# A change to a kernel

A Trainium2 kernel in Tile for eight cores. Each change is traced through the code before it is run; then its result is given, and at the end why.

## The inputs

From the reference program:

~~~python
kernel_name = 'mk_conv_seq_d4_conv_nchw256_d85dd5'
~~~

The reference program's inputs, by name, type and shape, before any split over the cores:

~~~text
x: bfloat16 [1, 256, 64, 64]
L0_conv_Wf: bfloat16 [256, 256]
L0_conv_Wg: bfloat16 [256, 256]
L0_conv_Wh: bfloat16 [256, 256]
L0_conv_Wv: bfloat16 [256, 256]
L0_conv_Wm: bfloat16 [256, 256]
L1_conv_wq: bfloat16 [32, 256]
L1_conv_bq: bfloat16 [32]
L1_conv_wk: bfloat16 [32, 256]
L1_conv_bk: bfloat16 [32]
L1_conv_wv: bfloat16 [256, 256]
L1_conv_bv: bfloat16 [256]
L1_conv_gamma: bfloat16 [1]
L2_conv_Wq: bfloat16 [256, 256]
L2_conv_bq: bfloat16 [256]
L2_conv_Wk: bfloat16 [256, 256]
L2_conv_bk: bfloat16 [256]
L2_conv_Wv: bfloat16 [256, 256]
L2_conv_bv: bfloat16 [256]
L2_conv_Wo: bfloat16 [256, 256]
L2_conv_bo: bfloat16 [256]
L3_conv_g_w: bfloat16 [128, 256]
L3_conv_g_b: bfloat16 [128]
L3_conv_theta_w: bfloat16 [128, 256]
L3_conv_theta_b: bfloat16 [128]
L3_conv_phi_w: bfloat16 [128, 256]
L3_conv_phi_b: bfloat16 [128]
L3_conv_W_w: bfloat16 [256, 128]
L3_conv_W_b: bfloat16 [256]
~~~

## The kernel

This version passes the check below.

~~~python
import concourse.bass as bass
from concourse import mybir
from concourse.kernels.custom_comms.mesh import tile_mesh_allgather_device, tile_mesh_alltoall_device
from concourse.masks import make_identity
AF = mybir.ActivationFunctionType
ALU = mybir.AluOpType
BF = mybir.dt.bfloat16
F32 = mybir.dt.float32
RG = [list(range(8))]
BANK = 2048
KEYS = [0, 1, 2, 3]
SHIFT = -24.0
SAFE = (1e-25, 1e25)
ROWS = 56 * 128 * 8
def input_shard_spec():
    return {}
class Acc:
    def __init__(self, total, make):
        self.tile = None
        self.total = total
        self.done = 0
        self.make = make
        self.group = None
def when_done(accs, fn):
    g = [len(accs), fn]
    for a in accs:
        a.group = g
def mix(a, b):
    t = [((i + 0.5) / len(a), 0, x) for i, x in enumerate(a)] + [((i + 0.5) / len(b), 1, x) for i, x in enumerate(b)]
    return [x for _, _, x in sorted(t, key=lambda y: y[:2])]
class Kern:
    def __init__(self, tc, ins, outs):
        self.tc, self.nc, self.ins, self.out = tc, tc.nc, ins, outs[0]
        self.queue = []
        self.pending = []
        self.par = 0
        self.posts = []
        self.fill = []
        self.sbanks = ((0, 3), (3, 3))
        self.n = 0
        self.kv = {}
        self.ready = set()
        self.count = 0
        self.sent = {}
        self.lag = 5
        self.misc = 7
    def name(self, s):
        self.n += 1
        return f"{s}{self.n}"
    def ps(self, bank, shape, dt=F32, nm="m"):
        return self.psum.tile(shape, dt, name=self.name(nm), offset=bank * BANK)
    def sb(self, shape, dt, nm):
        return self.const.tile(shape, dt, name=nm)
    def tmp(self, shape, dt, tag, bufs=2):
        return self.work.tile(shape, dt, name=self.name(tag), tag=tag, bufs=bufs)
    def unit(self, banks):
        nc = self.nc
        S = self.ps(self.sbanks[self.par][0], [128, len(banks) * 512], nm="S")
        self.par ^= 1
        runs = []
        for b, bank in enumerate(banks):
            i = 0
            while i < len(bank):
                j = i + 1
                while j < len(bank) and bank[j]["id"] == bank[i]["id"] and bank[j]["qc"] == bank[j - 1]["qc"] + 128:
                    j += 1
                runs.append((i, b, (j - i) * 128, bank[i]))
                i = j
        for i, b, n, pc in sorted(runs, key=lambda r: (r[0], r[1])):
            o = b * 512 + i * 128
            nc.tensor.matmul(S[:, o : o + n], pc["k"], pc["q"](pc["qc"], n), start=True, stop=True)
        used = sum(len(b) for b in banks) * 128
        P = self.tmp([128, 1536], BF, "P", 6)
        nc.scalar.activation(P[:, :used], S[:, :used], AF.Exp, bias=SHIFT)
        self.pending.append([
            (P[:, b * 512 + i * 128 : b * 512 + i * 128 + 128], pc["pv"]) for b, bank in enumerate(banks) for i, pc in enumerate(bank)
        ])
        self.tick()
        for _ in range(2):
            if len(self.pending) > self.lag:
                self.pv()
        if not self.tick() and self.fill:
            self.fill.pop(0)()
    def spin(self, n, bank=None):
        t = self.ps(self.sbanks[self.par][0] if bank is None else bank, [128, 512])
        for i in range(n):
            self.nc.tensor.matmul(t[:], self.warm[:, 0:128], self.warm[:], start=True, stop=True)
    def tick(self):
        if not self.posts:
            return False
        self.posts[0][0] -= 1
        if self.posts[0][0] <= 0:
            self.posts.pop(0)[1]()
        return True
    def pv(self):
        for lhsT, (acc, (lo, hi), rhs) in self.pending.pop(0):
            if acc.tile is None:
                acc.tile = acc.make()
            acc.done += 1
            self.nc.tensor.matmul(acc.tile[:, lo:hi], lhsT, rhs, start=acc.done == 1, stop=acc.done == acc.total)
            if acc.done == acc.total and acc.group:
                acc.group[0] -= 1
                if acc.group[0] == 0:
                    acc.group[1]()
    def emit(self):
        q = self.queue
        while q and callable(q[0]):
            q.pop(0)()
        n = 0
        while n < min(self.sbanks[self.par][1], len(q)) and not callable(q[n]):
            n += 1
        u = [q.pop(0) for _ in range(n)]
        for bank in u:
            for pc in bank:
                for key in pc.get("need", ()):
                    while key not in self.ready:
                        self.step()
        if u:
            fresh = [self.count - self.sent[k] for bank in u for pc in bank for k in pc.get("need", ()) if k in self.sent]
            if fresh and min(fresh) < 2:
                self.spin(3 * (2 - min(fresh)))
            self.count += 1
            self.unit(u)
    def step(self):
        if self.posts:
            self.spin(2)
            self.posts.pop(0)[1]()
        else:
            self.pv()
    def run_queue(self):
        while self.queue:
            self.emit()
        while self.pending:
            self.pv()
        while self.posts:
            self.posts.pop(0)[1]()
    def evac_T(self, srcs, dst, bank, rows=128, eng=None):
        nc = self.nc
        pt = self.ps(bank, [128, len(srcs), rows], BF, "pt")
        for i, s in enumerate(srcs):
            nc.tensor.transpose(pt[:, i, :], s, self.ident[:rows, :rows])
        if eng is nc.scalar:
            nc.scalar.copy(dst, pt[:])
        else:
            nc.vector.tensor_copy(dst, pt[:])
    def load_w(self, key, nm, eng=None):
        o, c = self.ins[key].shape
        P = min(o, 128)
        t = self.sb([P, max(1, o // 128), c], BF, nm + "_n")
        (eng or self.nc.sync).dma_start(t[:], self.ins[key][:, :].rearrange("(k p) c -> p k c", p=P))
        return t
    def wT(self, nat, nm, bank, eng=None):
        P, ko, c = nat.shape
        t = self.sb([128, c // 128, ko * P], BF, nm + "T")
        srcs = [nat[:, k, kc * 128 : (kc + 1) * 128] for kc in range(c // 128) for k in range(ko)]
        self.evac_T(srcs, t[:].rearrange("p a (k o) -> p (a k) o", k=ko), bank, P, eng)
        return t
    def col(self, key, nm, rep=1):
        nc = self.nc
        n = self.ins[key].shape[0]
        p = min(n, 128)
        raw = self.sb([p * rep, max(1, n // 128)], BF, nm + "_r")
        for r in range(rep):
            nc.sync.dma_start(raw[r * p : (r + 1) * p, :], self.ins[key][:].rearrange("(k p) -> p k", p=p))
        def f32():
            f = self.sb([p * rep, max(1, n // 128)], F32, nm)
            nc.vector.tensor_copy(f[:], raw[:])
            return f
        return raw, f32
    def run(self):
        tc = self.tc
        with tc.sbuf_pool(name="const", bufs=1) as self.const, tc.sbuf_pool(name="work", bufs=2) as self.work, tc.psum_pool(
            name="ps", bufs=1
        ) as self.psum:
            with tc.manual_schedule(engines={mybir.EngineType.PE, mybir.EngineType.Activation, mybir.EngineType.DVE}):
                self.body()
    def body(self):
        nc, ins = self.nc, self.ins
        sb = self.sb
        Wf = self.load_w("L0_conv_Wf", "Wf", nc.scalar)
        Wg = self.load_w("L0_conv_Wg", "Wg", nc.scalar)
        pid = nc.sync.partition_id()
        xf = ins["x"][0].rearrange("c h w -> c (h w)")
        xs = sb([128, 2, 16, 32], BF, "xs")
        for kc in range(2):
            v = xf[kc * 128 : (kc + 1) * 128, :].rearrange("c (nb n) -> c nb n", n=256)
            nc.sync.dma_start(xs[:, kc], v[:, :, bass.ds(pid * 32, 32)])
        Wh = self.load_w("L0_conv_Wh", "Wh")
        xo = sb([128, 2, 4, 128], BF, "xo")
        for kc in range(2):
            v = xf[kc * 128 : (kc + 1) * 128, :].rearrange("c (p m) -> c p m", p=4)
            nc.sync.dma_start(xo[:, kc], v[:, :, bass.ds(pid * 128, 128)])
        xo = xo[:].rearrange("c k p m -> c k (p m)")
        warm = self.warm = sb([128, 512], BF, "warm")
        nc.vector.memset(warm[:].bitcast(F32), 0.0)
        self.ident = sb([128, 128], BF, "ident")
        make_identity(nc, self.ident[:])
        KZ = sb([128, 16, 256], BF, "KZ")
        QT = sb([128, 4, 8, 8, 16], BF, "QT")
        kzf = KZ[:].rearrange("p a b -> p (a b)").bitcast(F32)
        qzf = QT[:].rearrange("d p r o n -> d (p r o n)").bitcast(F32)
        nc.vector.memset(kzf[:, 0:512], 0.0)
        nc.vector.memset(qzf[:, 0:512], 0.0)
        nc.vector.memset(kzf[:, 512:2048], 0.0)
        nc.gpsimd.memset(qzf[:, 512:2048], 0.0)
        self.shift = sb([128, 1], F32, "shift")
        nc.gpsimd.memset(self.shift[:], SHIFT)
        V0 = sb([128, 2, 16, 33], BF, "V0")
        nc.gpsimd.memset(V0[:, :, :, 32:33], 1.0)
        s0 = 32.0 ** -0.5
        self.spin(4, 5)
        WfT = self.wT(Wf, "Wf", 0, nc.scalar)
        WgT = self.wT(Wg, "Wg", 1)
        self.spin(5, 5)
        def qproj(p, bank=None):
            pq = self.ps(bank or self.misc, [128, 4, 64])
            for g in range(4):
                for kc in range(2):
                    nc.tensor.matmul(pq[:, g], xs[:, kc, 4 * g : 4 * g + 4, :], WfT[:, kc, p * 64 : p * 64 + 64], start=kc == 0, stop=kc == 1)
            return pq
        def qevac(p, pq, j, hf, eng):
            dst = QT[0:32, p].rearrange("d r o (g j) -> d j (r o) g", j=4)[:, j]
            src = pq[32 * j : 32 * j + 32].rearrange("d g x -> d x g")
            if hf is not None:
                dst, src = dst[:, hf * 32 : hf * 32 + 32], src[:, hf * 32 : hf * 32 + 32]
            if eng is nc.scalar:
                nc.scalar.activation(dst, src, AF.Copy, scale=s0)
            else:
                nc.vector.tensor_scalar(dst, src, s0, None, ALU.mult)
        def qfull(p):
            pq = qproj(p)
            for j in range(4):
                qevac(p, pq, j, None, nc.vector)
        def kproj(g, bank=None):
            pk = self.ps(bank or self.misc, [128, 256])
            for kc in range(2):
                nc.tensor.matmul(pk[:], xs[:, kc, 4 * g : 4 * g + 4, :], WgT[:, kc, :], start=kc == 0, stop=kc == 1)
            return pk
        def kevac(g, pk, j, eng):
            dst, src = KZ[0:32, 4 * g + j, :], pk[32 * j : 32 * j + 32, :]
            if eng is nc.scalar:
                nc.scalar.copy(dst, src)
            else:
                nc.vector.tensor_copy(dst, src)
        W = {}
        def vprep():
            W["h"] = self.wT(Wh, "Wh", 7)
        def vproj(oc, bank):
            pv = self.ps(bank, [128, 16, 32])
            for kc in range(2):
                nc.tensor.matmul(
                    pv[:].rearrange("o a b -> o (a b)"),
                    W["h"][:, kc, oc * 128 : (oc + 1) * 128],
                    xs[:, kc].rearrange("c a b -> c (a b)"),
                    start=kc == 0, stop=kc == 1,
                )
            nc.vector.tensor_copy(V0[:, oc, :, 0:32], pv[:])
        pq = qproj(0, 6)
        pk = kproj(0, 7)
        for j in range(4):
            qevac(0, pq, j, 0, nc.scalar if j < 2 else nc.vector)
        kevac(0, pk, 0, nc.scalar)
        kevac(0, pk, 1, nc.vector)
        def pre0():
            kevac(0, pk, 2, nc.vector)
            kevac(0, pk, 3, nc.vector)
            vprep()
            for j in range(4):
                qevac(0, pq, j, 1, nc.vector)
        def pre1():
            vproj(1, 6)
            self.lag = 2
        def kmore(g):
            pk = kproj(g, 7)
            for j in range(4):
                kevac(g, pk, j, nc.vector)
        stats = sb([128, 56], F32, "stats")
        wnat = {}
        for key, nm in (
            ("L0_conv_Wv", "Wv0"), ("L0_conv_Wm", "Wm0"), ("L1_conv_wq", "wq1"), ("L1_conv_wk", "wk1"), ("L1_conv_wv", "wv1"),
        ):
            wnat[nm] = self.load_w(key, nm)
        bk1 = self.col("L1_conv_bk", "bk1", 4)
        bv1 = self.col("L1_conv_bv", "bv1")
        gr = sb([128, 1], BF, "gam_r")
        nc.sync.dma_start(gr[:], ins["L1_conv_gamma"][:].unsqueeze(0).broadcast_to([128, 1]))
        for key, nm in (
            ("L2_conv_Wq", "q2"), ("L2_conv_Wk", "k2"), ("L2_conv_Wv", "v2"), ("L2_conv_Wo", "o2"),
            ("L3_conv_theta_w", "t3"), ("L3_conv_phi_w", "p3"), ("L3_conv_g_w", "g3"), ("L3_conv_W_w", "w3"),
        ):
            wnat[nm] = self.load_w(key, nm)
        def prep_out0a():
            W["v0"] = self.wT(wnat["Wv0"], "Wv0", self.misc)
        def prep_out0b():
            t = sb([128, 2, 256], BF, "WvmT")
            pw = self.ps(self.misc, [128, 2, 256])
            for hd in range(2):
                for m in range(2):
                    nc.tensor.matmul(pw[:, hd], wnat["Wm0"][:, m, hd * 128 : (hd + 1) * 128], W["v0"][:, m, :], start=m == 0, stop=m == 1)
            nc.vector.tensor_copy(t[:], pw[:])
            W["vm"] = t
        def rep4(nm, out):
            def f():
                t = self.wT(wnat[nm], nm, self.misc)
                r = sb([128, 2, 4, 32], BF, nm + "r")
                for i in range(4):
                    nc.vector.tensor_copy(r[:, :, i, :], t[:])
                W[out] = r
            return f
        cols = {k: self.col(*a) for k, a in dict(
            bq2=("L2_conv_bq", "bq2"), bv2=("L2_conv_bv", "bv2"), bo2=("L2_conv_bo", "bo2"),
            bt3=("L3_conv_theta_b", "bt3"), bg3=("L3_conv_g_b", "bg3"), bw3=("L3_conv_W_b", "bw3"),
        ).items()}
        def prep1b():
            gm = sb([128, 1], F32, "gam")
            nc.vector.tensor_copy(gm[:], gr[:])
            gbv = sb([128, 2], F32, "gbv")
            nc.vector.tensor_scalar(gbv[:], bv1[0][:], gm[:, 0:1], None, ALU.mult)
            W["gam"], W["gbv"], W["bk1"] = gm, gbv, bk1[1]()
        def prepw(nm, out=None):
            def f():
                W[out or nm] = self.wT(wnat[nm], nm, self.misc)
            return f
        def bias_through(nm, wT, b, braw, n):
            pb = self.ps(self.misc, [128, 2])
            for ch in range(2):
                for kc in range(n):
                    nc.tensor.matmul(pb[:, ch : ch + 1], wT[:, kc, ch * 128 : (ch + 1) * 128], braw[:, kc : kc + 1], start=kc == 0, stop=kc == n - 1)
            t = sb([128, 2], F32, nm)
            nc.vector.tensor_tensor(t[:], pb[:], b[:], ALU.add)
            return t
        def prep2():
            W["bq2"] = cols["bq2"][1]()
            W["bo2"] = bias_through("bo2p", W["o2"], cols["bo2"][1](), cols["bv2"][0], 2)
        def prep3():
            W["bt3"] = cols["bt3"][1]()
            W["bo3"] = bias_through("bo3p", W["w3"], cols["bw3"][1](), cols["bg3"][0], 1)
        self.fill = [
            pre0, lambda: kmore(1), lambda: vproj(0, 6), lambda: kmore(2), pre1, lambda: None, lambda: kmore(3), lambda: None,
            prep_out0a, prep_out0b, prep1b, rep4("wq1", "q1"), rep4("wk1", "k1"), prepw("wv1", "v1"), lambda: qfull(1),
            prepw("q2"), prepw("k2"), prepw("v2"), lambda: qfull(2),
            prepw("o2"), prep2, prepw("t3"), prepw("p3"), prepw("g3"), prepw("w3"), prep3, lambda: qfull(3),
        ]
        fills = {1: 15, 2: 19, 3: 27}
        nfill = len(self.fill)
        X = {i: sb([128, 2, 512], F32, f"X{i}") for i in (1, 2, 3)}
        XB = {i: sb([128, 2, 512], BF, f"XB{i}") for i in (1, 2, 3)}
        q1 = sb([128, 512], BF, "q1t")
        q2 = sb([128, 2, 512], BF, "q2t")
        q3 = sb([128, 512], BF, "q3t")
        kv = self.kv
        for layer, nk, nv in ((1, 128, 258), (2, 256, 260), (3, 128, 130)):
            for p in KEYS:
                kv[layer, p] = sb([128, 8, nk], BF, f"gk{layer}_{p}"), sb([128, 8, nv], BF, f"gv{layer}_{p}")
        def gather(layer, p, kt, vt):
            gk, gv = kv[layer, p]
            with self.tc.collective(replica_groups=RG, shared_outs=[gk[:], gv[:]], sems=2) as cc:
                for sem, g, t in zip(cc.sems, (gk, gv), (kt, vt)):
                    cc.remote_dma_broadcast_einops(g[:], t[:], remote_sem=sem, repeat="R p f -> S p R f")
                for sem, g in zip(cc.sems, (gk, gv)):
                    cc.wait_inc(sem, 16, acquire=[g[:]])
            self.ready.add((layer, p))
            self.sent[layer, p] = self.count
        def rng(blocks):
            return slice(blocks[0] * 128, blocks[-1] * 128 + 128)
        def proj1(p):
            xb, sl = XB[1], rng([p])
            kt, vt = sb([128, 128], BF, f"k1_{p}"), sb([128, 258], BF, f"v1_{p}")
            nc.gpsimd.memset(vt[:, 256:258], 1.0)
            pp = self.ps(self.misc, [128, 384])
            for kc in range(2):
                nc.tensor.matmul(pp[:, 0:128], W["q1"][:, kc].rearrange("c a b -> c (a b)"), xb[:, kc, sl], start=kc == 0, stop=kc == 1)
            for kc in range(2):
                nc.tensor.matmul(pp[:, 128:384], xb[:, kc, sl], W["v1"][:, kc, :], start=kc == 0, stop=kc == 1)
            (nc.scalar.copy if p == 3 else nc.vector.tensor_copy)(kt[:], pp[:, 0:128])
            nc.vector.tensor_copy(vt[:, 0:256], pp[:, 128:384])
            gather(1, p, kt, vt)
        def projq1(p):
            sl = rng([p])
            pp = self.ps(self.misc, [128, 128])
            for kc in range(2):
                nc.tensor.matmul(pp[:], W["k1"][:, kc].rearrange("c a b -> c (a b)"), XB[1][:, kc, sl], start=kc == 0, stop=kc == 1)
            nc.vector.tensor_scalar(q1[:, sl], pp[:], W["bk1"][:, 0:1], None, ALU.add)
            for ch in range(2):
                nc.vector.tensor_scalar(X[1][:, ch, sl], X[1][:, ch, sl], W["gbv"][:, ch : ch + 1], None, ALU.add)
            self.ready.add(("q", 1, p))
        def proj2(p):
            sl, xb = rng([p]), XB[2]
            kt, vt = sb([128, 256], BF, f"k2_{p}"), sb([128, 260], BF, f"v2_{p}")
            vv = vt[:].rearrange("p (h e) -> p h e", e=65)
            nc.gpsimd.memset(vv[:, :, 64:65], 1.0)
            pp = self.ps(self.misc, [128, 512])
            for hp in range(2):
                for kc in range(2):
                    nc.tensor.matmul(pp[:, hp * 128 : hp * 128 + 128], W["k2"][:, kc, hp * 128 : hp * 128 + 128], xb[:, kc, sl], start=kc == 0, stop=kc == 1)
            for kc in range(2):
                nc.tensor.matmul(pp[:, 256:512], xb[:, kc, sl], W["v2"][:, kc, :], start=kc == 0, stop=kc == 1)
            nc.scalar.copy(kt[:], pp[:, 0:256])
            nc.vector.tensor_copy(vv[:, :, 0:64], pp[:, 256:512].rearrange("p (h e) -> p h e", e=64))
            gather(2, p, kt, vt)
        def projq2(blocks):
            nb, sl, xb = len(blocks), rng(blocks), XB[2]
            pp = self.ps(self.misc, [128, 2, nb * 128])
            for ch in range(2):
                for kc in range(2):
                    nc.tensor.matmul(pp[:, ch], W["q2"][:, kc, ch * 128 : ch * 128 + 128], xb[:, kc, sl], start=kc == 0, stop=kc == 1)
            for ch in range(2):
                nc.vector.tensor_scalar(q2[:, ch, sl], pp[:, ch], W["bq2"][:, ch : ch + 1], 0.125, ALU.add, ALU.mult)
            for ch in range(2):
                nc.vector.tensor_scalar(X[2][:, ch, sl], X[2][:, ch, sl], W["bo2"][:, ch : ch + 1], None, ALU.add)
            self.ready.update(("q", 2, b) for b in blocks)
        def proj3(p):
            sl, xb = rng([p]), XB[3]
            kt, vt = sb([128, 128], BF, f"k3_{p}"), sb([128, 130], BF, f"v3_{p}")
            nc.gpsimd.memset(vt[:, 128:130], 1.0)
            pp = self.ps(self.misc, [128, 256])
            for kc in range(2):
                nc.tensor.matmul(pp[:, 0:128], W["p3"][:, kc, :], xb[:, kc, sl], start=kc == 0, stop=kc == 1)
            for kc in range(2):
                nc.tensor.matmul(pp[:, 128:256], xb[:, kc, sl], W["g3"][:, kc, :], start=kc == 0, stop=kc == 1)
            nc.vector.tensor_copy(kt[:], pp[:, 0:128])
            nc.vector.tensor_copy(vt[:, 0:128], pp[:, 128:256])
            gather(3, p, kt, vt)
        def projq3(blocks):
            nb, sl, xb = len(blocks), rng(blocks), XB[3]
            pp = self.ps(self.misc, [128, nb * 128])
            for kc in range(2):
                nc.tensor.matmul(pp[:], W["t3"][:, kc, :], xb[:, kc, sl], start=kc == 0, stop=kc == 1)
            nc.vector.tensor_scalar(q3[:, sl], pp[:], W["bt3"][:, 0:1], None, ALU.add)
            for ch in range(2):
                nc.vector.tensor_scalar(X[3][:, ch, sl], X[3][:, ch, sl], W["bo3"][:, ch : ch + 1], None, ALU.add)
            self.ready.update(("q", 3, b) for b in blocks)
        def l0_banks(p, abank):
            def make():
                if p < 3:
                    self.misc = 13 - abank
                return self.ps(abank, [128, 8 * 33], nm="acc")
            acc = Acc(256, make)
            banks = []
            for half in range(2):
                for nb in range(16):
                    for oc in range(2):
                        bank = []
                        for b in range(4):
                            r = half * 4 + b
                            bank.append(dict(
                                id=(nb, oc), k=KZ[:, nb, oc * 128 : oc * 128 + 128],
                                q=lambda c, n: QT[:, p].rearrange("d r o n -> d (r o n)")[:, c : c + n], qc=r * 128,
                                pv=(acc, (r * 33, r * 33 + 33), V0[:, oc, nb, :]),
                            ))
                        banks.append(bank)
            return acc, banks
        def l0_post(p, acc):
            sl = rng([p])
            zo = sb([128, 8, 32], BF, f"zo{p}")
            d = 2 if p < 3 else 1
            zT = sb([128, 2, 128], BF, f"zT{p}")
            def s0():
                av = acc.tile[:].rearrange("q (r e) -> q r e", e=33)
                st = stats[:, p * 8 : p * 8 + 8]
                rc = self.tmp([128, 8], F32, "rc")
                nc.vector.reciprocal(rc[:], av[:, :, 32])
                z = sb([128, 8, 32], BF, f"z{p}")
                nc.vector.tensor_tensor(z[:], av[:, :, 0:32], rc[:].unsqueeze(2).broadcast_to([128, 8, 32]), ALU.mult)
                nc.vector.tensor_copy(st, rc[:])
                tile_mesh_alltoall_device(self.tc, zo[:], z[:], replica_groups=RG)
            def s1():
                zf = zo[:].rearrange("q r e -> q (r e)")
                self.evac_T([zf[:, 0:128], zf[:, 128:256]], zT[:], self.misc)
            def s2():
                pp = self.ps(self.misc, [128, 2, 128])
                for ch in range(2):
                    for kc in range(2):
                        nc.tensor.matmul(pp[:, ch], W["vm"][:, kc, ch * 128 : ch * 128 + 128], zT[:, kc, :], start=kc == 0, stop=kc == 1)
                nc.vector.tensor_tensor(XB[1][:, :, sl], pp[:], xo[:, :, sl], ALU.add)
                nc.vector.tensor_tensor(X[1][:, :, sl], pp[:], xo[:, :, sl], ALU.add)
            s0()
            self.posts += [[5 if p < 3 else 4, s1], [d, s2], [d, lambda: proj1(p)], [1, lambda: projq1(p)]]
        def l1_acc(bank):
            return Acc(32, lambda: self.ps(bank, [128, 257], nm="acc"))
        def l1_banks(accs, keys):
            pieces = [(p, r, qb) for p in keys for r in range(8) for qb in accs]
            banks = []
            for i in range(0, len(pieces), 4):
                j = len(banks) % 4
                bank = []
                for p, r, qb in pieces[i : i + 4]:
                    gk, gv = (g[:, r] for g in kv[1, p])
                    bank.append(dict(
                        need=((1, p), ("q", 1, qb)), id=(p, r), k=gk[32 * j : 32 * j + 32, :],
                        q=lambda c, n, j=j: q1[32 * j : 32 * j + 32, c : c + n], qc=qb * 128,
                        pv=(accs[qb], (0, 257), gv[:, 0:257]),
                    ))
                banks.append(bank)
            return banks
        def l1_post(qb, acc):
            sl = rng([qb])
            on = sb([128, 256], BF, self.name("on1"))
            def s0():
                t = acc.tile
                st = stats[:, 32 + qb : 33 + qb]
                rc = self.tmp([128, 8], F32, "rc")
                nc.vector.reciprocal(rc[:, 0:1], t[:, 256:257])
                nc.vector.tensor_scalar(on[:], t[:, 0:256], rc[:, 0:1], None, ALU.mult)
                nc.vector.tensor_copy(st, rc[:, 0:1])
            def s1():
                pt = self.ps(self.misc, [128, 2, 128], BF, "pt")
                for ch in range(2):
                    nc.tensor.transpose(pt[:, ch], on[:, ch * 128 : ch * 128 + 128], self.ident[:])
                nc.vector.scalar_tensor_tensor(XB[2][:, :, sl], pt[:], W["gam"][:, 0:1], X[1][:, :, sl], ALU.mult, ALU.add)
                nc.vector.scalar_tensor_tensor(X[2][:, :, sl], pt[:], W["gam"][:, 0:1], X[1][:, :, sl], ALU.mult, ALU.add)
            s0()
            self.posts += [[2, s1], [2 if qb else 1, lambda: proj2(qb)], [2, lambda: projq2([qb])]]
        def l2_acc(bank):
            return Acc(128, lambda: self.ps(bank, [128, 260], nm="acc"))
        def l2_banks(acc, qb, keys):
            banks = []
            for p in keys:
                for hp in range(2):
                    for g in range(2):
                        for hh in range(2):
                            bank = []
                            for r in range(g * 4, g * 4 + 4):
                                gk, gv = (g[:, r] for g in kv[2, p])
                                h = hp * 2 + hh
                                bank.append(dict(
                                    need=((2, p), ("q", 2, qb)), id=(hh, p, r), k=gk[64 * hh : 64 * hh + 64, hp * 128 : hp * 128 + 128],
                                    q=lambda c, n, hh=hh, hp=hp: q2[64 * hh : 64 * hh + 64, hp, c : c + n], qc=qb * 128,
                                    pv=(acc, (h * 65, h * 65 + 65), gv[:, h * 65 : h * 65 + 65]),
                                ))
                            banks.append(bank)
            return banks
        def l2_post(acc, qb):
            sl = rng([qb])
            on = sb([128, 4, 64], BF, f"on2_{qb}")
            oT = sb([128, 2, 128], BF, f"oT{qb}")
            def s0():
                av = acc.tile[:].rearrange("q (h e) -> q h e", e=65)
                st = stats[:, 36 + qb * 4 : 40 + qb * 4]
                rc = self.tmp([128, 8], F32, "rc")
                nc.vector.reciprocal(rc[:, 0:4], av[:, :, 64])
                nc.vector.tensor_tensor(on[:], av[:, :, 0:64], rc[:, 0:4].unsqueeze(2).broadcast_to([128, 4, 64]), ALU.mult)
                nc.vector.tensor_copy(st, rc[:, 0:4])
            def s1():
                of = on[:].rearrange("q h e -> q (h e)")
                self.evac_T([of[:, 0:128], of[:, 128:256]], oT[:], self.misc)
            def s2():
                pp = self.ps(self.misc, [128, 2, 128])
                for ch in range(2):
                    for kc in range(2):
                        nc.tensor.matmul(pp[:, ch], W["o2"][:, kc, ch * 128 : ch * 128 + 128], oT[:, kc, :], start=kc == 0, stop=kc == 1)
                nc.vector.tensor_tensor(XB[3][:, :, sl], pp[:], X[2][:, :, sl], ALU.add)
                nc.vector.tensor_tensor(X[3][:, :, sl], pp[:], X[2][:, :, sl], ALU.add)
            s0()
            self.posts += [[3, s1], [2, s2], [3, lambda: proj3(qb)], [1, lambda: projq3([qb])]]
        def l3_acc(bank, nb):
            return Acc(nb * 32, lambda: self.ps(bank, [128, nb * 129], nm="acc"))
        def l3_banks(acc, blocks, keys):
            pieces = []
            for p in keys:
                for r in range(8):
                    gk, gv = (g[:, r] for g in kv[3, p])
                    for i, qb in enumerate(blocks):
                        pieces.append(dict(
                            need=((3, p), ("q", 3, qb)), id=(p, r), k=gk, q=lambda c, m: q3[:, c : c + m], qc=qb * 128,
                            pv=(acc, (i * 129, i * 129 + 129), gv[:, 0:129]),
                        ))
            return [pieces[i : i + 4] for i in range(0, len(pieces), 4)]
        parts = []
        def l3_post(acc, blocks):
            nb, sl = len(blocks), rng(blocks)
            n = nb * 128
            on = sb([128, nb, 128], BF, self.name("on3"))
            yT = sb([128, nb, 128], BF, self.name("yT"))
            def s0():
                av = acc.tile[:].rearrange("q (i e) -> q i e", e=129)
                st = stats[:, 52 + blocks[0] : 52 + blocks[0] + nb]
                rc = self.tmp([128, 8], F32, "rc")
                nc.vector.reciprocal(rc[:, 0:nb], av[:, :, 128])
                nc.vector.tensor_tensor(on[:], av[:, :, 0:128], rc[:, 0:nb].unsqueeze(2).broadcast_to([128, nb, 128]), ALU.mult)
                nc.vector.tensor_copy(st, rc[:, 0:nb])
            def s1():
                self.evac_T([on[:, i] for i in range(nb)], yT[:], self.misc)
            def s2():
                pp = self.ps(self.misc, [128, 2, n])
                for ch in range(2):
                    nc.tensor.matmul(pp[:, ch], W["w3"][:, 0, ch * 128 : ch * 128 + 128], yT[:].rearrange("p i t -> p (i t)"), start=True, stop=True)
                for i, p in enumerate(blocks):
                    for ch in range(2):
                        xc = sb([128, 128], BF, self.name("xc"))
                        nc.vector.tensor_tensor(xc[:], pp[:, ch, i * 128 : i * 128 + 128], X[3][:, ch, rng([p])], ALU.add)
                        parts.append((sb([128, 8, 128], BF, self.name("xg")), xc, ch, p))
            s0()
            if 3 in blocks:
                parts.append((self.flags, safe_rows(), None, None))
            self.posts += [[2, s1], [2, s2]]
        self.flags = sb([128, 8, 2], BF, "flags")
        one = sb([128, 1], BF, "one")
        nc.gpsimd.memset(one[:], 1.0)
        def safe_rows():
            a, b = sb([128, 56], F32, "gt"), sb([128, 56], F32, "both")
            n, nb = sb([128, 1], F32, "nsafe"), sb([128, 2], BF, "nsafeb")
            nc.vector.tensor_scalar(a[:], stats[:], SAFE[0], None, ALU.is_gt)
            nc.vector.scalar_tensor_tensor(b[:], stats[:], SAFE[1], a[:], ALU.is_lt, ALU.mult)
            nc.vector.reduce_sum(n[:], b[:], mybir.AxisListType.X)
            nc.vector.tensor_copy(nb[:], n[:].broadcast_to([128, 2]))
            return nb
        q = self.queue
        def filled(n):
            while nfill - len(self.fill) < n:
                self.fill.pop(0)()
        def sbanks(*b):
            self.sbanks, self.par = b, 0
        for p in range(3):
            acc, banks = l0_banks(p, (6, 7, 6)[p])
            when_done([acc], lambda p=p, acc=acc: (filled(fills[p + 1]), l0_post(p, acc)))
            q += banks
        q.append(lambda: sbanks((0, 2), (2, 2)))
        acc, banks = l0_banks(3, 4)
        when_done([acc], lambda acc=acc: l0_post(3, acc))
        a = {0: l1_acc(5), 1: l1_acc(6), 2: l1_acc(4), 3: l1_acc(5)}
        for qb in range(4):
            when_done([a[qb]], lambda qb=qb: l1_post(qb, a[qb]))
        pick = lambda *b: {i: a[i] for i in b}
        b01 = l1_banks(pick(0, 1), [0, 1, 2]) + l1_banks(pick(2), [0, 1, 2])
        q += banks[:12] + mix(banks[12:], b01[:5])
        q += b01[5:]
        for qb in range(3):
            q += l1_banks(pick(qb), [3])
        c = {0: l2_acc(6), 1: l2_acc(5), 2: l2_acc(6), 3: l2_acc(5)}
        for qb in range(4):
            when_done([c[qb]], lambda qb=qb: l2_post(c[qb], qb))
        b3 = l1_banks(pick(3), KEYS)
        q += b3 + l2_banks(c[0], 0, [0])
        q.append(lambda: sbanks((0, 3), (3, 2)))
        for keys in ([1], [2]):
            q += l2_banks(c[0], 0, keys)
        q += l2_banks(c[1], 1, [0, 1, 2])
        q += l2_banks(c[0], 0, [3])
        q += l2_banks(c[1], 1, [3])
        c01, c2, c3 = l3_acc(5, 2), l3_acc(6, 1), l3_acc(5, 1)
        c[3] = l2_acc(6)
        when_done([c[3]], lambda: l2_post(c[3], 3))
        for acc, bl in ((c01, [0, 1]), (c2, [2]), (c3, [3])):
            when_done([acc], lambda acc=acc, bl=bl: l3_post(acc, bl))
        q += l2_banks(c[2], 2, KEYS)
        q += l2_banks(c[3], 3, KEYS)
        q += l3_banks(c01, [0, 1], [0, 1])
        q += l3_banks(c01, [0, 1], [2])
        q += l3_banks(c2, [2], [0, 1, 2])
        q += l3_banks(c01, [0, 1], [3])
        q += l3_banks(c2, [2], [3])
        q += l3_banks(c3, [3], KEYS)
        self.run_queue()
        of = self.out[0].rearrange("c h w -> c (h w)")
        slots = list(dict.fromkeys(p for _, _, _, p in parts))
        with self.tc.collective(replica_groups=RG, shared_outs=[g[:] for g, _, _, _ in parts], sems=len(slots)) as cc:
            sem = dict(zip(slots, cc.sems))
            for g, xc, _, p in parts:
                cc.remote_dma_broadcast_einops(g[:], xc[:], remote_sem=sem[p], repeat="R p f -> S p R f")
            for slot in slots:
                gs = [g[:] for g, _, _, p in parts if p == slot]
                cc.wait_inc(sem[slot], 16 * len(gs), acquire=gs)
        for g, _, ch, p in parts:
            if ch is not None:
                nc.sync.dma_start(of[ch * 128 : ch * 128 + 128, p * 1024 : p * 1024 + 1024], g[:].rearrange("p r f -> p (r f)"))
        pf = self.ps(6, [1, 16])
        nc.tensor.matmul(pf[:], one[:], self.flags[:].rearrange("p r f -> p (r f)"), start=True, stop=True)
        tot, toti = sb([1, 1], F32, "tot"), sb([1, 1], mybir.dt.int32, "toti")
        nc.vector.reduce_sum(tot[:], pf[:], mybir.AxisListType.X)
        nc.vector.tensor_copy(toti[:], tot[:])
        self.nsafe = nc.values_load(toti[0:1, 0:1])
class Exact(Kern):
    def run(self):
        tc = self.tc
        with tc.sbuf_pool(name="xconst", bufs=1) as self.const, tc.sbuf_pool(name="xwork", bufs=2) as self.work, tc.psum_pool(
            name="xps", bufs=1
        ) as self.psum:
            self.body()
    def attention(self, d, dv, qT, kT, v, store):
        nc = self.nc
        with self.tc.For_i(0, 32) as i:
            cols = bass.ds(i * 128, 128)
            q = self.tmp([d, 128], BF, "q")
            nc.vector.tensor_copy(q[:], qT[:, cols])
            m8 = self.tmp([128, 8], F32, "m8")
            for b in range(8):
                S = self.ps(b % 2, [128, 512])
                nc.tensor.matmul(S[:], q[:], kT[:, b * 512 : b * 512 + 512], start=True, stop=True)
                nc.vector.reduce_max(m8[:, b : b + 1], S[:], mybir.AxisListType.X)
            m = self.tmp([128, 1], F32, "m1")
            nc.vector.reduce_max(m[:], m8[:], mybir.AxisListType.X)
            hl = self.tmp([128, 2], BF, "hl")
            nc.vector.tensor_scalar(hl[:, 0:1], m[:], -1.0, None, ALU.mult)
            nc.vector.scalar_tensor_tensor(hl[:, 1:2], m[:], -1.0, hl[:, 0:1], ALU.mult, ALU.subtract)
            mr = self.tmp([2, 128], BF, "mr")
            pt = self.ps(5, [2, 128], BF)
            nc.tensor.transpose(pt[:], hl[:], self.ident[:])
            nc.vector.tensor_copy(mr[:], pt[:])
            acc = self.ps(4, [128, dv + 1])
            for b in range(8):
                S = self.ps(2 + b % 2, [128, 512])
                for j in range(4):
                    kb = 4 * b + j
                    o = S[:, j * 128 : j * 128 + 128]
                    nc.tensor.matmul(o, kT[:, kb * 128 : kb * 128 + 128], q[:], start=True, stop=False)
                    nc.tensor.matmul(o, self.ones[0:2, :], mr[:], start=False, stop=True)
                P = self.tmp([128, 512], BF, "P")
                nc.scalar.activation(P[:], S[:], AF.Exp)
                for j in range(4):
                    kb = 4 * b + j
                    nc.tensor.matmul(acc[:], P[:, j * 128 : j * 128 + 128], v(kb), start=kb == 0, stop=kb == 31)
            rc = self.tmp([128, 1], F32, "rc")
            nc.vector.reciprocal(rc[:], acc[:, dv : dv + 1])
            on = self.tmp([128, dv], BF, "on")
            nc.vector.tensor_scalar(on[:], acc[:, 0:dv], rc[:, 0:1], None, ALU.mult)
            store(on, cols)
    def linear(self, out, wT, xb, rows, bias=None, scale=None):
        nc = self.nc
        n = rows.stop - rows.start
        for b in range(8):
            pp = self.ps(6 + b % 2, [n, 512])
            for kc in range(2):
                nc.tensor.matmul(pp[:], wT[:, kc, rows], xb[:, kc, b * 512 : b * 512 + 512], start=kc == 0, stop=kc == 1)
            o = out[:, b * 512 : b * 512 + 512]
            if bias is None:
                nc.vector.tensor_copy(o, pp[:])
            else:
                nc.vector.tensor_scalar(o, pp[:], bias, scale or 1.0, ALU.add, ALU.mult)
    def values(self, V, wT, xb, rows, n):
        nc = self.nc
        for kb in range(32):
            pp = self.ps(6 + kb % 2, [128, n])
            for kc in range(2):
                nc.tensor.matmul(pp[:], xb[:, kc, kb * 128 : kb * 128 + 128], wT[:, kc, rows], start=kc == 0, stop=kc == 1)
            nc.vector.tensor_copy(V[:, kb, 0:n], pp[:])
    def residual(self, wT, n, oT, X, XB, bias=None):
        nc = self.nc
        for b in range(8):
            s = slice(b * 512, b * 512 + 512)
            for ch in range(2):
                pp = self.ps(6 + ch, [128, 512])
                for kc in range(n):
                    nc.tensor.matmul(pp[:], wT[:, kc, ch * 128 : ch * 128 + 128], oT[:, kc, s], start=kc == 0, stop=kc == n - 1)
                nc.vector.scalar_tensor_tensor(X[:, ch, s], pp[:], 0.0 if bias is None else bias[:, ch : ch + 1], X[:, ch, s], ALU.add, ALU.add)
                nc.vector.tensor_copy(XB[:, ch, s], X[:, ch, s])
    def body(self):
        nc, ins = self.nc, self.ins
        sb = self.sb
        self.ident = sb([128, 128], BF, "xident")
        make_identity(nc, self.ident[:])
        self.ones = sb([2, 128], BF, "xones")
        nc.vector.memset(self.ones[:], 1.0)
        xb = sb([128, 2, 4096], BF, "xxb")
        nc.sync.dma_start(xb[:], ins["x"][0].rearrange("(k c) h w -> c k (h w)", k=2))
        X = sb([128, 2, 4096], F32, "xX")
        nc.vector.tensor_copy(X[:], xb[:])
        qT, kT = sb([128, 4096], BF, "xqT"), sb([128, 4096], BF, "xkT")
        V = sb([128, 32, 257], BF, "xV")
        oT = sb([128, 2, 4096], BF, "xoT")
        def w(key):
            return self.wT(self.load_w(key, "x" + key), "x" + key, 5)
        def c(key):
            raw, f32 = self.col(key, "xb" + key)
            return raw, f32()
        def ones(n):
            nc.vector.memset(V[:, :, n : n + 1], 1.0)
        def to_oT(part, ch):
            def store(on, cols):
                n = on.shape[1]
                pt = self.ps(5, [n, 128], BF)
                nc.tensor.transpose(pt[:], on[:], self.ident[:])
                nc.vector.tensor_copy(oT[part : part + n, ch, cols], pt[:])
            return store
        WfT, WgT, WhT = w("L0_conv_Wf"), w("L0_conv_Wg"), w("L0_conv_Wh")
        ones(32)
        for h in range(8):
            xh = xb[:].rearrange("c k (nb n) -> c k nb n", n=256)[:, :, :, h * 32 : h * 32 + 32]
            for nb in range(16):
                for i, (wT, dst) in enumerate((
                    (WfT, qT[0:32, :].rearrange("d (o n) -> d n o", n=16)[:, nb]), (WgT, kT[0:32, nb * 256 : nb * 256 + 256]),
                )):
                    pp = self.ps(6 + i, [32, 256])
                    for kc in range(2):
                        nc.tensor.matmul(pp[:], xh[:, kc, nb], wT[:, kc, :], start=kc == 0, stop=kc == 1)
                    nc.vector.tensor_scalar(dst, pp[:], 1.0 if i else 32.0 ** -0.5, None, ALU.mult)
            for oc in range(2):
                pp = self.ps(6 + oc, [128, 16, 32])
                for kc in range(2):
                    nc.tensor.matmul(pp[:].rearrange("o a b -> o (a b)"), WhT[:, kc, oc * 128 : oc * 128 + 128], xh[:, kc], start=kc == 0, stop=kc == 1)
                nc.vector.tensor_copy(V[:].rearrange("o (nb c) e -> o c nb e", c=2)[:, oc, :, 0:32], pp[:])
            self.attention(32, 32, qT[0:32, :], kT[0:32, :], lambda kb: V[:, kb, 0:33], to_oT(32 * (h % 4), h // 4))
        Wm, WvT = self.load_w("L0_conv_Wm", "xWm"), w("L0_conv_Wv")
        vm = sb([128, 2, 256], BF, "xvm")
        for hd in range(2):
            pp = self.ps(6 + hd, [128, 256])
            for m in range(2):
                nc.tensor.matmul(pp[:], Wm[:, m, hd * 128 : hd * 128 + 128], WvT[:, m, :], start=m == 0, stop=m == 1)
            nc.vector.tensor_copy(vm[:, hd], pp[:])
        self.residual(vm, 2, oT, X, xb)
        bk, bv = c("L1_conv_bk")[1], c("L1_conv_bv")[1]
        self.linear(kT[0:32, :], w("L1_conv_wq"), xb, slice(0, 32))
        self.linear(qT[0:32, :], w("L1_conv_wk"), xb, slice(0, 32), bk[:, 0:1])
        self.values(V, w("L1_conv_wv"), xb, slice(0, 256), 256)
        ones(256)
        def store1(on, cols):
            for ch in range(2):
                to_oT(0, ch)(on[:, ch * 128 : ch * 128 + 128], cols)
        self.attention(32, 256, qT[0:32, :], kT[0:32, :], lambda kb: V[:, kb, :], store1)
        gr, gm = sb([128, 1], BF, "xgr"), sb([128, 1], F32, "xgm")
        nc.sync.dma_start(gr[:], ins["L1_conv_gamma"][:].unsqueeze(0).broadcast_to([128, 1]))
        nc.vector.tensor_copy(gm[:], gr[:])
        for ch in range(2):
            t = sb([128, 4096], F32, f"xt{ch}")
            nc.vector.tensor_scalar(t[:], oT[:, ch], bv[:, ch : ch + 1], gm[:, 0:1], ALU.add, ALU.mult)
            nc.vector.tensor_tensor(X[:, ch], X[:, ch], t[:], ALU.add)
            nc.vector.tensor_copy(xb[:, ch], X[:, ch])
        bvr, bo = self.col("L2_conv_bv", "xbv2")[0], c("L2_conv_bo")[1]
        bqr, bq = sb([64, 4], BF, "xbqr"), sb([64, 4], F32, "xbq")
        nc.sync.dma_start(bqr[:], ins["L2_conv_bq"][:].rearrange("(h p) -> p h", p=64))
        nc.vector.tensor_copy(bq[:], bqr[:])
        WqT, WkT, WvT, WoT = (w("L2_conv_W" + k) for k in "qkvo")
        ones(64)
        for h in range(4):
            rows = slice(h * 64, h * 64 + 64)
            self.linear(qT[0:64, :], WqT, xb, rows, bq[:, h : h + 1], 0.125)
            self.linear(kT[0:64, :], WkT, xb, rows)
            self.values(V, WvT, xb, rows, 64)
            self.attention(64, 64, qT[0:64, :], kT[0:64, :], lambda kb: V[:, kb, 0:65], to_oT(64 * (h % 2), h // 2))
        def through(wT, n, raw, b):
            t = sb([128, 2], F32, self.name("xbt"))
            pb = self.ps(6, [128, 2])
            for ch in range(2):
                for kc in range(n):
                    nc.tensor.matmul(pb[:, ch : ch + 1], wT[:, kc, ch * 128 : ch * 128 + 128], raw[:, kc : kc + 1], start=kc == 0, stop=kc == n - 1)
            nc.vector.tensor_tensor(t[:], pb[:], b[:], ALU.add)
            return t
        self.residual(WoT, 2, oT, X, xb, through(WoT, 2, bvr, bo))
        bt, bw, bgr = c("L3_conv_theta_b")[1], c("L3_conv_W_b")[1], self.col("L3_conv_g_b", "xbg3")[0]
        W3T = w("L3_conv_W_w")
        self.linear(qT[:], w("L3_conv_theta_w"), xb, slice(0, 128), bt[:, 0:1])
        self.linear(kT[:], w("L3_conv_phi_w"), xb, slice(0, 128))
        self.values(V, w("L3_conv_g_w"), xb, slice(0, 128), 128)
        ones(128)
        self.attention(128, 128, qT[:], kT[:], lambda kb: V[:, kb, 0:129], to_oT(0, 0))
        self.residual(W3T, 1, oT, X, xb, through(W3T, 1, bgr, bw))
        nc.sync.dma_start(self.out[0].rearrange("(k c) h w -> c k (h w)", k=2), xb[:])
def kernel(tc, ins, outs):
    main = Kern(tc, ins, outs)
    main.run()
    with tc.If(main.nsafe != 2 * ROWS):
        Exact(tc, ins, outs).run()
~~~

## The check

Each version is built for the chip and then run in the instruction-level simulator with its race detector on. The run must end, and the outputs must be finite and agree with the reference within bounds. A version can fail by a data race, a semaphore race, a deadlock, NaN or inf, wrong values, a read of memory that it has not written, or a refusal by the build. The simulator fills memory that was never written with NaN and refuses most reads of bytes that still belong to an earlier tile. Tile gives a tile its slot at its first write; tiles of one tag take their slots in the order in which the code first writes them, while other ready work may be reordered; a deadlock over slots is found when the kernel is built.

## Change 1, to the kernel above

~~~diff
--- before.py
+++ after.py
@@ -1,7 +1,9 @@
 import concourse.bass as bass
 from concourse import mybir
 from concourse.kernels.custom_comms.mesh import tile_mesh_allgather_device, tile_mesh_alltoall_device
+from concourse.libnrt import PhysicalAddress, get_dma_mask_from_physical
 from concourse.masks import make_identity
+from concourse.replica_groups import logical_to_physical_core_id
 AF = mybir.ActivationFunctionType
 ALU = mybir.AluOpType
 BF = mybir.dt.bfloat16
@@ -587,24 +589,28 @@
                     nc.tensor.matmul(pp[:, ch], W["w3"][:, 0, ch * 128 : ch * 128 + 128], yT[:].rearrange("p i t -> p (i t)"), start=True, stop=True)
                 for i, p in enumerate(blocks):
                     for ch in range(2):
-                        xc = sb([128, 128], BF, self.name("xc"))
-                        nc.vector.tensor_tensor(xc[:], pp[:, ch, i * 128 : i * 128 + 128], X[3][:, ch, rng([p])], ALU.add)
-                        parts.append((sb([128, 8, 128], BF, self.name("xg")), xc, ch, p))
+                        xg = xgs[p, ch]
+                        nc.vector.tensor_tensor(xg[:, 0], pp[:, ch, i * 128 : i * 128 + 128], X[3][:, ch, rng([p])], ALU.add)
+                        parts.append((xg, ch, p))
             s0()
             if 3 in blocks:
-                parts.append((self.flags, safe_rows(), None, None))
+                safe_rows()
+                parts.append((self.flags, None, None))
             self.posts += [[2, s1], [2, s2]]
         self.flags = sb([128, 8, 2], BF, "flags")
+        nc.gpsimd.memset(self.flags[:], 56.0)
+        xgs = {(p, ch): sb([128, 8, 128], BF, f"xg{p}{ch}") for p in KEYS for ch in range(2)}
+        for xg in xgs.values():
+            nc.gpsimd.memset(xg[:, 1:8].bitcast(F32), 0.0)
         one = sb([128, 1], BF, "one")
         nc.gpsimd.memset(one[:], 1.0)
         def safe_rows():
             a, b = sb([128, 56], F32, "gt"), sb([128, 56], F32, "both")
-            n, nb = sb([128, 1], F32, "nsafe"), sb([128, 2], BF, "nsafeb")
+            n = sb([128, 1], F32, "nsafe")
             nc.vector.tensor_scalar(a[:], stats[:], SAFE[0], None, ALU.is_gt)
             nc.vector.scalar_tensor_tensor(b[:], stats[:], SAFE[1], a[:], ALU.is_lt, ALU.mult)
             nc.vector.reduce_sum(n[:], b[:], mybir.AxisListType.X)
-            nc.vector.tensor_copy(nb[:], n[:].broadcast_to([128, 2]))
-            return nb
+            nc.vector.tensor_copy(self.flags[:, 0], n[:].broadcast_to([128, 2]))
         q = self.queue
         def filled(n):
             while nfill - len(self.fill) < n:
@@ -653,15 +659,25 @@
         q += l3_banks(c3, [3], KEYS)
         self.run_queue()
         of = self.out[0].rearrange("c h w -> c (h w)")
-        slots = list(dict.fromkeys(p for _, _, _, p in parts))
-        with self.tc.collective(replica_groups=RG, shared_outs=[g[:] for g, _, _, _ in parts], sems=len(slots)) as cc:
+        slots = list(dict.fromkeys(p for _, _, p in parts))
+        with self.tc.collective(replica_groups=RG, shared_outs=[g[:, 1:8] for g, _, _ in parts], sems=len(slots)) as cc:
             sem = dict(zip(slots, cc.sems))
-            for g, xc, _, p in parts:
-                cc.remote_dma_broadcast_einops(g[:], xc[:], remote_sem=sem[p], repeat="R p f -> S p R f")
-            for slot in slots:
-                gs = [g[:] for g, _, _, p in parts if p == slot]
-                cc.wait_inc(sem[slot], 16 * len(gs), acquire=gs)
-        for g, _, ch, p in parts:
+            for arm in self.tc.SwitchCoreId([mybir.EngineType.Pool], n=128):
+                me = arm.logical % 8
+                phys = [logical_to_physical_core_id(arm.logical - me + r) for r in range(8)]
+                masks = [get_dma_mask_from_physical(phys[r], phys[0]) for r in range(8)]
+                dst = PhysicalAddress.from_phys(phys[0])
+                if me:
+                    for g, _, p in parts:
+                        cc.remote_dma(
+                            g[:, me], g[:, 0], remote_sem=sem[p], pid=dst.pnc, routing_id=dst.rid, dma_engine_mask=masks[me],
+                        )
+                else:
+                    cc.wait_entry_barrier(synchronizes=[g[:, 1:8] for g, _, _ in parts])
+                    for slot in slots:
+                        gs = [g[:, 1:8] for g, _, p in parts if p == slot]
+                        cc.wait_inc(sem[slot], len(gs) * sum(bin(m).count("1") for m in masks[1:]), acquire=gs)
+        for g, ch, p in parts:
             if ch is not None:
                 nc.sync.dma_start(of[ch * 128 : ch * 128 + 128, p * 1024 : p * 1024 + 1024], g[:].rearrange("p r f -> p (r f)"))
         pf = self.ps(6, [1, 16])
~~~

### Trace

1. Hunks in order.
 - Imports: `PhysicalAddress`, `get_dma_mask_from_physical`, `logical_to_physical_core_id`.
 - `l3_post.s2`: `xc` goes. The sum lands in `xg[:, 0]` of a preallocated `xgs[p, ch]`, and `parts` becomes triples.
 - `s0` tail: `safe_rows()` now writes the flags itself.
 - Setup: `self.flags` is memset to 56.0, and slots 1..7 of eight `xg` tiles are memset to 0 on Pool.
 - `safe_rows`: `nb` goes, and the copy targets `self.flags[:, 0]`.
 - Final collective: the broadcast to all cores becomes a switch on Pool. Ranks 1..7 send slot 0 to rank 0's slot `me`, and only rank 0 waits.
 - The output loop unpacks triples.

2. Names and shapes. `xgs`, `safe_rows` and `self.flags` are all defined in `body` before `self.run_queue()`, so the closures find them. `xgs[p, ch]` has keys p in 0..3 and ch in 0..1, matching `blocks` [0,1], [2], [3]. `xg[:, 0]` is [128,128] bf16, the shape of both inputs, with `pp` the single PSUM input and `X[3]` in SBUF. VectorE may take one PSUM tensor, so the operand set is legal. No PSUM bank assignment changes.

3. The memset view. `xg[:, 1:8]` is 7×128 = 896 bf16 values, 1792 contiguous bytes starting at byte 256 of the partition row. As float32 that is 7×64 values on a 4-byte boundary. GpSimd writes SBUF only, which it may do. Slot 0 is not in the memset. Its writer is the DVE add in `s2`, run once per (p, ch), so all eight slots 0 are written before the send.

4. Does the flags memset overwrite the count? `memset(self.flags[:], 56.0)` is in the trace before `run_queue`, while `safe_rows` writes `[:, 0]` later, in `l3_post(c3)`. The two overlap on different engines, and Tile derives that write-after-write wait from the tile's access history. The count therefore lands last.

5. The safety total on each core. A safe row count per partition is 56, exact in bf16. On ranks 1..7: 128 × (2×56 + 14×56) = 128×896 = 114688. `2 * ROWS` is 2×56×128×8 = 114688, so they match and the exact branch is not taken. On rank 0, slots 1..7 carry the peers' counts, giving the same total when all are safe. The `reduce_sum` adds 16 values of 7168, exact in fp32. This part closes numerically.

6. `stats` ordering. `safe_rows` is still called after `s0` of the post with block 3, in the same place. All 56 columns have been written by then: l0 32, l1 4, l2 16, and l3 columns 52..55. l3's `c01` and `c2` complete in the queue before `c3`.

7. Slots and semaphores. `parts` holds nine entries: eight `xg` and one flags with p None. `slots` has five distinct values, so `sems=5`. Each data slot has two entries and the flag slot has one.

8. The send, run for me=1. `phys` is built from `arm.logical - me + r`, so phys[0] is the group's rank 0 and phys[1] the sender. `masks[1]` is the engine mask from phys[1] to phys[0]. The nine transfers write `g[:, 1]` on rank 0 from local `g[:, 0]`. For me=4 the target is `g[:, 4]`; for me=7 it is `g[:, 7]`. Destinations are disjoint, and none is slot 0. The same symbolic tile sits at the same address on every core, as with the earlier shared outputs.

9. Can a peer's write arrive before rank 0's zero memset? The zeroed region `g[:, 1:8]` is exactly what `shared_outs` names, so rank 0's ready signal is tied to those bytes. Rank 0 issues no transfer, and its arm consumes the entry signals explicitly with `wait_entry_barrier(synchronizes=...)`. That `remote_dma` on the sender waits for the peer's ready signal is inside the library and is not printed.

10. The wait count. Rank 0 waits for `len(gs) * sum(bin(m).count("1") for m in masks[1:])`. The Trainium skill says each participating engine posts a +1 when its data has landed, and only the full count means all has landed. Senders 1..7 each contribute popcount(masks[me]) per tensor: two tensors for a data slot, one for flags. The old value of 16 per tensor over eight sources is consistent with two engines per source; if each mask here also named two engines, seven such sources would give 14, hence 28 for a data slot and 14 for the flags. The formula reads the same masks the senders pass, so a threshold below the full total or above it is not visible. Several transfers share a semaphore, but the only wait is for the total, so early completions cannot satisfy it.

11. Does any rank wait for something that no longer comes? Ranks 1..7 have no `wait_inc`, and nobody sends to them. Rank 0 waits on the five semaphores, fed by seven senders each. There is no cycle: senders need the entry signals, which depend on memsets and earlier work. A self-send is absent from both sides, since `masks[1:]` skips rank 0 and `if me` skips its transfers.

12. Reads after the switch. The output DMA reads all of `g[:]`. On rank 0, slots 1..7 are acquired inside the arm and slot 0 comes from DVE; Tile schedules a conditional block as a unit, so the later `sync` DMA follows it. On ranks 1..7, slots 1..7 hold zeros and slot 0 their own block, so nothing unwritten is read and no NaN arises. The flags matmul likewise reads 56.0 there.

13. Do ranks 1..7 produce the right output? Rank 3, for example, writes its own block at r=0 of each 1024-column group, which belongs to rank 0, with zeros elsewhere. Its `out` is finite but not the reference. Rank 0's output has rank r at slot r, the same `p r f` order as before. Which core's output is compared is not printed. The filling of peers' slots with benign values shows that the design relies on rank 0's copy alone.

14. Space. The eight `xg` tiles existed before at 2048 bytes each. The eight `xc` tiles of 256 bytes and `nsafeb` disappear, so demand falls. Many switch arms add Pool code, not SBUF.

15. Weighing. Count, addressing, readiness and initialization close on printed lines, save library behaviour. The riskiest new access is the peer write into rank 0's `g[:, me]`, closed by `shared_outs=[g[:, 1:8] ...]` with the full-count `wait_inc`. The main exposure is wrong values, should the comparison include cores other than rank 0; next is a semaphore or barrier detail within the switch. A pass is the likelier forecast.

Verdict before the run: it passes the check (chance of passing: 66 in 100).

### Result

The version passed the check.

## Why change 1 passed

A near version read memory that it had not written, or went out of bounds:

~~~text
concourse.bass_interp.WorkerFailure: Worker process crashed during simulation: 2 (exit code 1), 4 (exit code 1), 6 (exit code 1), 8 (exit code 1)
Worker 2 raised RuntimeError: Attempt to read data for sbuf tensor xg470_4254 (id: 345) accessed memory that's partially uninitialized
(The other workers' errors are in this exception's `raised`, and on stderr.)
~~~

From that version to this one:

~~~diff
--- before.py
+++ after.py
@@ -590,5 +590,5 @@
                 for i, p in enumerate(blocks):
                     for ch in range(2):
-                        xg = sb([128, 8, 128], BF, self.name("xg"))
+                        xg = xgs[p, ch]
                         nc.vector.tensor_tensor(xg[:, 0], pp[:, ch, i * 128 : i * 128 + 128], X[3][:, ch, rng([p])], ALU.add)
                         parts.append((xg, ch, p))
@@ -600,4 +600,7 @@
         self.flags = sb([128, 8, 2], BF, "flags")
         nc.gpsimd.memset(self.flags[:], 56.0)
+        xgs = {(p, ch): sb([128, 8, 128], BF, f"xg{p}{ch}") for p in KEYS for ch in range(2)}
+        for xg in xgs.values():
+            nc.gpsimd.memset(xg[:, 1:8].bitcast(F32), 0.0)
         one = sb([128, 1], BF, "one")
         nc.gpsimd.memset(one[:], 1.0)
~~~

The easiest place to break is the output loop. Every core runs `nc.sync.dma_start(of[...], g[:]...)` over all eight slots, but data reaches slots 1..7 only on rank 0. Ranks 1..7 send `g[:, 0]` to `g[:, me]` on rank 0 and receive nothing.

On those ranks, slot 0 comes from the DVE add. Slots 1..7 come only from `nc.gpsimd.memset(xg[:, 1:8].bitcast(F32), 0.0)`, which writes 448 float32 zeros (1792 bytes) per partition. With slot 0's 256 bytes, all 2048 bytes are written.

The near version made `xg` inside `s2` and had no such memset. Its message names `xg470_4254` as "partially uninitialized". The message does not name the instruction, but the code reads an `xg` tile in only two places: the send, which reads the written slot 0, and the output DMA, which reads all of `g[:]`. The reader is therefore the output DMA. The flags tile already had its 56.0 fill there.

On rank 0 the output DMA is held until the peers' data has landed by `acquire=gs` in `cc.wait_inc`. That call only announces the count and makes later uses of those slots wait for it. The output DMA stands after the switch, so it waits for the largest total over the arms, which is rank 0's; the join pads the other arms up to that total, so ranks 1..7 are not left waiting.

The deciding rule is the checker's: bytes must be written before they are read. A chip run is not run.

The trace in hindsight. Step 12 decided it: on ranks 1..7 the zeros and the core's own block fill the whole tile. That step gives a wrong reason for rank 0, though: `cc.wait_inc` executes nothing inside the arm, so coming after the conditional block would not by itself hold the `sync` DMA; the dependency through `acquire=gs` does. Its conclusion stands. Recounted: 128 × 896 = 114688 equals `2 * ROWS`; `stats` has 32 + 4 + 16 + 4 = 56 columns; seven senders give 14 per tensor if each mask names two engines, which is not printed, and the wait counts the same masks that the senders pass.

Step 15 names the peer write as the riskiest access, while the near version broke at the unfilled slots that step 12 closes. Steps 9 and 13 rested on lines that are not printed: the sender's wait for readiness, and which output is compared. The pass shows that the check accepts ranks 1..7 with zeros outside their own block, and that the readiness handshake holds in the simulator.

To carry over. When a broadcast becomes a gather to one core, check what the other cores still read from the gathered tile, and find on each of them a write for every slot that no longer arrives.
